# A change to a kernel

A Trainium2 kernel in Tile for eight cores. Each change is traced through the code before it is run; then its result is given, and at the end why.

## The inputs

From the reference program:

~~~python
kernel_name = 'mk_seq_postln_d1_jaxref_r4_c9e7ab'
_drawn_inputs = setup_float32
def setup_float32(seed: int=0):
    np.random.seed(seed)
    _w = jnp.asarray
    def _L0_attn_setup():
        import jax, jax.numpy as jnp
        import numpy as np
        B, T, D_MODEL, D_STATE = (8, 512, 256, 64)
        key = jax.random.key(0)
        ks = jax.random.split(key, 11)
        def lecun(k, shape):
            fan_in = shape[0]
            return jax.random.normal(k, shape, jnp.float32) / jnp.sqrt(jnp.float32(fan_in))
        return {'x': jax.random.normal(ks[0], (B, T, D_MODEL), jnp.float32), 'W_in': lecun(ks[1], (D_MODEL, D_STATE)), 'b_in': jnp.zeros((D_STATE,), jnp.float32), 'W_gate': lecun(ks[2], (D_MODEL, D_MODEL)), 'b_gate': jnp.zeros((D_MODEL,), jnp.float32), 'A': lecun(ks[3], (D_STATE, D_STATE)), 'Bm': lecun(ks[4], (D_STATE, D_STATE)), 'C': lecun(ks[5], (D_MODEL, D_STATE)), 'D': lecun(ks[6], (D_MODEL, D_STATE)), 'W_out': lecun(ks[7], (D_MODEL, D_MODEL)), 'b_out': jnp.zeros((D_MODEL,), jnp.float32)}
    _L0_attn_in = _L0_attn_setup()
    def _L0_ffn_setup():
        import jax, jax.numpy as jnp
        import numpy as np
        def _binarize(w):
            alpha = jax.lax.stop_gradient(jnp.mean(jnp.abs(w), axis=1, keepdims=True))
            bw = alpha * jnp.sign(w)
            return w + jax.lax.stop_gradient(bw - w)
        key = jax.random.key(0)
        k1, k2, k3, k4, k5 = jax.random.split(key, 5)
        D, H = (256, 1024)
        x = jax.random.normal(k1, (64, 196, D), dtype=jnp.float32)
        w1 = jax.random.normal(k2, (H, D), dtype=jnp.float32) * 0.02
        b1 = jax.random.normal(k3, (H,), dtype=jnp.float32) * 0.02
        w2 = jax.random.normal(k4, (D, H), dtype=jnp.float32) * 0.02
        b2 = jax.random.normal(k5, (D,), dtype=jnp.float32) * 0.02
        return {'x': x, 'w1': w1, 'b1': b1, 'w2': w2, 'b2': b2}
    _L0_ffn_in = _L0_ffn_setup()
    _d = {'L0_attn_x': _L0_attn_in['x'], 'L0_attn_W_in': _L0_attn_in['W_in'], 'L0_attn_b_in': _L0_attn_in['b_in'], 'L0_attn_W_gate': _L0_attn_in['W_gate'], 'L0_attn_b_gate': _L0_attn_in['b_gate'], 'L0_attn_A': _L0_attn_in['A'], 'L0_attn_Bm': _L0_attn_in['Bm'], 'L0_attn_C': _L0_attn_in['C'], 'L0_attn_D': _L0_attn_in['D'], 'L0_attn_W_out': _L0_attn_in['W_out'], 'L0_attn_b_out': _L0_attn_in['b_out'], 'L0_ffn_w1': _L0_ffn_in['w1'], 'L0_ffn_b1': _L0_ffn_in['b1'], 'L0_ffn_w2': _L0_ffn_in['w2'], 'L0_ffn_b2': _L0_ffn_in['b2']}
    _x0 = _d['L0_attn_x']
    _d['L0_attn_x'] = jax.random.normal(jax.random.fold_in(jax.random.key(0), 1), (2, 4096, 256), dtype=_x0.dtype)
    del _x0
    return _d
def setup_float32(seed=0):
    import zlib
    import numpy as np
    out = dict(_drawn_inputs(seed))
    spreads = {'L0_attn_b_in': (0.0, 0.52), 'L0_attn_b_gate': (0.0, 0.727), 'L0_attn_b_out': (0.0, 0.1)}
    factors = {'L0_ffn_b1': 8.0, 'L0_ffn_b2': 2.923}
    for name, (base, spread) in spreads.items():
        noise = np.random.default_rng([zlib.crc32(name.encode()), seed]).standard_normal(out[name].shape)
        drawn = base * np.exp(spread * noise) if base else spread * noise
        out[name] = jnp.asarray(drawn.astype(out[name].dtype))
    for name, factor in factors.items():
        out[name] = (out[name] * factor).astype(out[name].dtype)
    return out
def setup_inputs():
    return {k: jnp.asarray(v).astype(jnp.bfloat16) for k, v in setup_float32(0).items()}
~~~

## The kernel

This version passes the check below.

~~~python
import numpy as np
import concourse.bass as bass
import concourse.tile as tile
from concourse import mybir
from concourse.libnrt import PhysicalAddress, logical_to_physical_core_id
from concourse.masks import make_identity
from concourse.replica_groups import get_dma_mask_from_physical
BF = mybir.dt.bfloat16
F16 = mybir.dt.float16
F32 = mybir.dt.float32
AF = mybir.ActivationFunctionType
OP = mybir.AluOpType
AX = mybir.AxisListType
NT = 1024
L = 8
C = 128
HC = 3
WARM = 18
HALF = 64
UC = HALF + HC
EPS = 1e-5
NDUMMY = 10
PIECES = ((0, 1), (1, 3), (3, 5), (5, 7), (7, 8))
def input_shard_spec():
    return {}
def kernel(tc, ins, outs):
    nc = tc.nc
    x = ins["L0_attn_x"]
    xf = x[:, :, :].rearrange("b t d -> (b t) d")
    of = outs[0][:, :, :].rearrange("b t d -> (b t) d")
    pid = nc.sync.partition_id()
    tbl = np.ones((8, 64), np.float32)
    tbl[0] = 0.0
    tbl[4] = 0.0
    mtab = nc.inline_tensor(tbl)
    with tc.sbuf_pool(name="k", bufs=1) as kp, tc.psum_pool(name="ps", bufs=2) as pp, \
            tc.sbuf_pool(name="wk", bufs=4) as wk, tc.manual_schedule():
        body(tc, nc, ins, xf, of, pid, mtab, kp, pp, wk)
def body(tc, nc, ins, xf, of, pid, mtab, kp, pp, wk):
    def rows(nme):
        return ins[nme][:, :].rearrange("(k p) s -> p k s", p=128)
    def sb(shape, name, dt=BF):
        return kp.tile(shape, dt, name=name)
    win = sb([128, 2, 64], "win")
    sab = sb([64, 2, 64], "sab")
    bi = sb([128, 1], "bi")
    nc.scalar.dma_start(out=win[:], in_=rows("L0_attn_W_in"))
    nc.scalar.dma_start(out=sab[:, 0, :], in_=ins["L0_attn_Bm"][:, :])
    nc.scalar.dma_start(out=sab[:, 1, :], in_=ins["L0_attn_A"][:, :])
    for hf in range(2):
        nc.gpsimd.dma_start(out=bi[hf * 64:hf * 64 + 64, :], in_=ins["L0_attn_b_in"][:].unsqueeze(1))
    mask = sb([64, 1], "mask", F32)
    xs = sb([128, L, 256], "xs")
    xh = sb([HC * L, 256], "xh")
    xsrc = xf[bass.ds(pid * NT, NT), :].rearrange("(p j) d -> p j d", p=128)
    hbase = ((pid + 7) % 8) * NT + (NT - HC * L)
    nc.sync.dma_start(out=xs[:, 6:8, :], in_=xsrc[:, 6:8, :])
    nc.sync.dma_start(out=xh[:], in_=xf[bass.ds(hbase, HC * L), :])
    nc.sync.dma_start(out=mask[:], in_=mtab[bass.ds(pid, 1), :].rearrange("o p -> p o"))
    nc.sync.dma_start(out=xs[:, 0:6, :], in_=xsrc[:, 0:6, :])
    wg = sb([128, 2, 256], "wg")
    cdr = sb([128, 2, 2, 64], "cdr")
    wo = sb([128, 2, 256], "wo")
    w1 = sb([128, 8, 256], "w1")
    w2 = sb([128, 2, 1024], "w2")
    nc.sync.dma_start(out=wg[:], in_=rows("L0_attn_W_gate"))
    nc.sync.dma_start(out=cdr[:, 0, :, :], in_=rows("L0_attn_C"))
    nc.sync.dma_start(out=cdr[:, 1, :, :], in_=rows("L0_attn_D"))
    nc.sync.dma_start(out=w1[:], in_=rows("L0_ffn_w1"))
    nc.sync.dma_start(out=wo[:], in_=rows("L0_attn_W_out"))
    nc.sync.dma_start(out=w2[:], in_=rows("L0_ffn_w2"))
    brow = sb([10, 128], "brow")
    vecs = sb([1, 512], "vecs")
    nc.gpsimd.dma_start(out=brow[0:2, :], in_=ins["L0_attn_b_gate"][:].rearrange("(k p) -> k p", p=128))
    nc.gpsimd.dma_start(out=brow[2:10, :], in_=ins["L0_ffn_b1"][:].rearrange("(k p) -> k p", p=128))
    scr = sb([128, 512], "scr")
    nc.vector.memset(scr[:], 0.0)
    ident = sb([128, 128], "ident")
    make_identity(nc, ident[:])
    nc.gpsimd.dma_start(out=vecs[:, 0:256], in_=ins["L0_attn_b_out"][:].unsqueeze(0))
    nc.gpsimd.dma_start(out=vecs[:, 256:512], in_=ins["L0_ffn_b2"][:].unsqueeze(0))
    tiny = sb([128, 8], "tiny", F32)
    nc.scalar.activation(tiny[:, 0:1], scr[:, 0:1], AF.Gelu)
    bd = sb([128, 2, 128], "bd")
    nc.vector.memset(bd[:], 0.0)
    winz = sb([128, 2, 2, 128], "winz")
    nc.vector.memset(winz[:], 0.0)
    cdz = sb([128, 2, 2, 256], "cdz")
    nc.vector.memset(cdz[:], 0.0)
    mhalf = sb([128, 1], "mhalf", F32)
    nc.gpsimd.memset(mhalf[:], -0.5)
    ones = sb([1, 128], "ones")
    nc.gpsimd.memset(ones[:], 1.0)
    for hf in range(2):
        nc.vector.tensor_copy(winz[:, hf, :, hf * 64:hf * 64 + 64], win[:])
    for hf in range(2):
        nc.vector.tensor_copy(bd[hf * 64:hf * 64 + 64, :, hf * 64:hf * 64 + 64], sab[:])
    bi32 = sb([128, 1], "bi32", F32)
    nc.vector.tensor_copy(bi32[:], bi[:])
    nident = sb([128, 128], "nident")
    ident2 = sb([128, 128], "ident2")
    nc.gpsimd.tensor_scalar(nident[:], ident[:], -1.0, None, OP.mult)
    nc.gpsimd.tensor_scalar(ident2[:], ident[:], 2.0, None, OP.mult)
    xT = sb([128, 2, L, C + HC], "xT")
    us = sb([128, L, UC], "us")
    def xtr(a, b, eng1):
        n = b - a
        pt = pp.tile([128, 2, n, 128], BF, name="ptx", tag="pa")
        for k in range(2):
            for j in range(a, b):
                nc.tensor.transpose(pt[:, k, j - a, :], xs[:, j, k * 128:(k + 1) * 128], ident[:])
        nc.vector.tensor_copy(xT[:, 0, a:b, HC:], pt[:, 0])
        if eng1 is nc.scalar:
            nc.scalar.copy(xT[:, 1, a:b, HC:], pt[:, 1])
        else:
            nc.vector.tensor_copy(xT[:, 1, a:b, HC:], pt[:, 1])
    def umm(a, b, tag):
        pu = pp.tile([128, b - a, UC], F32, name="pu", tag=tag, bufs=1)
        for k in range(2):
            for hf in range(2):
                nc.tensor.matmul(pu[:], winz[:, hf, k, :], xT[:, k, a:b, hf * HALF:hf * HALF + UC],
                                 start=(k == 0 and hf == 0), stop=(k == 1 and hf == 1))
        nc.vector.tensor_scalar(us[:, a:b, :], pu[:], bi32[:], None, OP.add)
        nc.vector.tensor_scalar(us[0:64, a:b, 0:HC], us[0:64, a:b, 0:HC], mask[:], None, OP.mult)
    warm = pp.tile([128, 512], F32, name="warm", tag="P3", bufs=1)
    for _ in range(NDUMMY):
        nc.tensor.matmul(warm[:], scr[:, 0:128], scr[:], start=True, stop=True)
    xtr(6, 8, nc.scalar)
    ph = pp.tile([128, 2, HC * L], BF, name="phx", tag="pa")
    for k in range(2):
        nc.tensor.transpose(ph[:, k, :], xh[:, k * 128:(k + 1) * 128], ident[0:HC * L, 0:HC * L])
    nc.vector.tensor_copy(xT[:, :, :, 0:HC], ph[:].rearrange("p k (c j) -> p k j c", j=L))
    umm(6, 8, "P0")
    xtr(0, 3, nc.scalar)
    hw = [sb([128, L, HALF], f"h{q}", F16) for q in range(HC + 1)]
    hm = hw[HC]
    pvs = [None] * (HC + 1)
    START = HC * L - WARM
    def vmm(q):
        j0 = max(0, START - q * L)
        pvs[q] = pp.tile([128, L, HALF], F32, name="pv", tag="pv")
        nc.tensor.matmul(pvs[q][:, j0:, :], bd[:, 0, :], us[:, j0:, q:q + HALF], start=True, stop=False, skip_group_check=True)
    def step(s):
        q, j = s // L, s % L
        if s > START:
            prev = hw[(s - 1) // L][:, (s - 1) % L, :]
            nc.tensor.matmul(pvs[q][:, j, :], bd[:, 1, :], prev, start=False, stop=(j == L - 1), skip_group_check=True)
        nc.scalar.activation(hw[q][:, j, :], pvs[q][:, j, :], AF.Tanh)
    b32 = sb([128, 10], "b32", F32)
    cd = sb([128, 2, 2, 2, 64], "cd")
    woh = sb([128, 2, 256], "woh")
    tg = sb([128, 2, L, C], "tg")
    eq = sb([128, 2, L, C], "eq")
    sw1T = sb([128, 2, 1024], "sw1T")
    bw2T = sb([128, 8, 256], "bw2T")
    s1 = sb([128, 8, 256], "s1")
    s2 = sb([128, 2, 1024], "s2")
    a1 = sb([128, 8], "a1", F32)
    a2 = sb([128, 2, 4], "a2", F32)
    a2s = sb([128, 2], "a2s", F32)
    b2b = sb([128, 256], "b2b", F32)
    Ps = [None] * 4
    def f_bias():
        pbt = pp.tile([128, 10], BF, name="pbt", tag="pa")
        nc.tensor.transpose(pbt[:], brow[:], ident[0:10, 0:10])
        nc.vector.tensor_scalar(b32[:, 0:2], pbt[:, 0:2], 0.5, None, OP.mult)
        nc.vector.tensor_copy(b32[:, 2:10], pbt[:, 2:10])
    def f_cdup():
        for dup in range(2):
            nc.gpsimd.tensor_copy(cd[:, :, :, dup, :], cdr[:])
    def f_cd():
        pc = pp.tile([128, 2, 256], BF, name="pc", tag="pa")
        for i in range(2):
            for m in range(2):
                nc.tensor.transpose(pc[:, i, m * 128:m * 128 + 128], cd[:, i, m, :, :].rearrange("p a s -> p (a s)"), ident[:])
        for hf in range(2):
            nc.vector.tensor_copy(cdz[hf * 64:hf * 64 + 64, :, hf, :], pc[hf * 64:hf * 64 + 64, :, :])
    gt = {}
    def f_gate(g, m, tag):
        gs = slice(g * 4, g * 4 + 4)
        pg = pp.tile([128, 4, C], F32, name="pg", tag=tag, bufs=1)
        for k in range(2):
            nc.tensor.matmul(pg[:], wg[:, k, m * 128:m * 128 + 128], xT[:, k, gs, HC:], start=(k == 0), stop=(k == 1))
        gt[g, m] = pg
    def f_gact(g, m, h):
        js = slice(g * 4 + h * 2, g * 4 + h * 2 + 2)
        nc.scalar.activation(tg[:, m, js, :], gt[g, m][:, h * 2:h * 2 + 2, :], AF.Tanh, bias=b32[:, m:m + 1], scale=0.5)
    def f_pq(g, m):
        gs = slice(g * 4, g * 4 + 4)
        pq = pp.tile([128, 4, C], F32, name="pq", tag="pa")
        nc.tensor.matmul(pq[:], nident[:], xT[:, m, gs, HC:], start=True, stop=False, skip_group_check=True)
        for hf in range(2):
            nc.tensor.matmul(pq[:, :, hf * 64:hf * 64 + 64], cdz[:, 1, hf, m * 128:m * 128 + 128],
                             us[:, gs, HC:], start=False, stop=(hf == 1), skip_group_check=True)
        nc.vector.scalar_tensor_tensor(eq[:, m, gs, :], tg[:, m, gs, :], 1.0, pq[:], OP.add, OP.mult)
    def f_woh():
        nc.vector.tensor_scalar(woh[:], wo[:], 0.5, None, OP.mult)
    def f_P(j):
        if j % 2 == 0:
            Ps[j // 2] = pp.tile([128, 2, 256], F32, name="P", tag=f"P{j // 2}", bufs=1)
        pr = Ps[j // 2][:, j % 2, :]
        nc.tensor.matmul(pr, ones[:], vecs[:, 0:256], start=(j % 2 == 0), stop=False, skip_group_check=True)
        nc.tensor.matmul(pr, ident2[:], xs[:, j, :], start=False, stop=False, skip_group_check=True)
        for k in range(2):
            nc.tensor.matmul(pr, xT[:, k, j, HC:], wo[:, k, :], start=False, stop=False, skip_group_check=True)
        for k in range(2):
            nc.tensor.matmul(pr, eq[:, k, j, :], woh[:, k, :], start=False, stop=False, skip_group_check=True)
    def f_sign1(t):
        nc.scalar.activation(s1[:, t, :], w1[:, t, :], AF.Sign)
    def f_abs1(t):
        nc.vector.tensor_reduce(a1[:, t:t + 1], w1[:, t, :], AX.X, OP.add, apply_absolute_value=True)
    def f_scale1(ts):
        for t in ts:
            nc.vector.tensor_scalar(s1[:, t, :], s1[:, t, :], a1[:, t:t + 1], 1.0 / 256, OP.mult, OP.mult)
    def f_sign2(k, t):
        nc.scalar.activation(s2[:, k, t * 256:t * 256 + 256], w2[:, k, t * 256:t * 256 + 256], AF.Sign)
    def f_abs2(k, t):
        nc.vector.tensor_reduce(a2[:, k, t:t + 1], w2[:, k, t * 256:t * 256 + 256], AX.X, OP.add, apply_absolute_value=True)
    def f_scale2():
        nc.vector.tensor_reduce(a2s[:], a2[:], AX.X, OP.add)
        for k in range(2):
            nc.vector.tensor_scalar(s2[:, k, :], s2[:, k, :], a2s[:, k:k + 1], 1.0 / 1024, OP.mult, OP.mult)
    def f_w1T(k, hh):
        pw = pp.tile([128, 4, 128], BF, name="pw", tag="pa")
        for t in range(4):
            nc.tensor.transpose(pw[:, t, :], s1[:, hh * 4 + t, k * 128:k * 128 + 128], ident[:])
        nc.vector.tensor_copy(sw1T[:, k, hh * 512:hh * 512 + 512].rearrange("p (t f) -> p t f", t=4), pw[:])
    def f_w2T(k, hh):
        pw = pp.tile([128, 4, 128], BF, name="pw", tag="pa")
        for t in range(4):
            nc.tensor.transpose(pw[:, t, :], s2[:, k, (hh * 4 + t) * 128:(hh * 4 + t) * 128 + 128], ident[:])
        nc.vector.tensor_copy(bw2T[:, hh * 4:hh * 4 + 4, k * 128:k * 128 + 128], pw[:])
    def f_b2():
        pb = pp.tile([128, 256], F32, name="pb", tag="pa")
        nc.tensor.matmul(pb[:], ones[:], vecs[:, 256:512], start=True, stop=True)
        nc.vector.tensor_copy(b2b[:], pb[:])
    fill = {s: [] for s in range(START, (HC + 1) * L)}
    def at(s, f, *a):
        fill[START + s].append(lambda: f(*a))
    at(0, umm, 0, 3, "P1")
    at(0, xtr, 3, 6, nc.vector)
    at(1, umm, 3, 6, "P2")
    at(1, f_cdup)
    at(1, vmm, 1)
    at(2, f_bias)
    at(2, f_cd)
    gl = [(0, 0), (0, 1), (1, 0), (1, 1)]
    for i, (g, m) in enumerate(gl):
        at(2 + 2 * i, f_gate, g, m, f"P{i}")
        at(3 + 2 * i, f_gact, g, m, 0)
        at(4 + 2 * i, f_gact, g, m, 1)
        at(5 + 2 * i, f_pq, g, m)
    at(8, vmm, 2)
    at(16, vmm, 3)
    at(8, f_woh)
    for j in range(8):
        at(9 + (j if j < 4 else j), f_P, j)
    for t in range(8):
        at(4 + t, f_abs1, t)
        at(7 + t, f_sign1, t)
    at(11, f_scale1, range(0, 4))
    at(12, f_w1T, 0, 0)
    at(13, f_w1T, 1, 0)
    at(14, f_scale1, range(4, 8))
    at(15, f_w1T, 0, 1)
    at(16, f_w1T, 1, 1)
    for i in range(8):
        at(10 + i, f_sign2, i // 4, i % 4)
        at(10 + i, f_abs2, i // 4, i % 4)
    at(17, f_scale2)
    at(13, f_b2)
    late = [lambda k=k, hh=hh: f_w2T(k, hh) for hh in range(2) for k in range(2)]
    x1 = sb([128, L, 256], "x1")
    x1b = sb([128, L, 256], "x1b")
    x1T = sb([128, 2, L, 128], "x1T")
    evs = [sb([128, 8, (b - a) * 256], f"ev{a}") for a, b in PIECES]
    T = {}
    def stats(src):
        st = wk.tile([128, 6], F32, name="st")
        mv = wk.tile([128, 2], F32, name="mv")
        rs = wk.tile([128, 1], F32, name="rs")
        nc.vector.bn_stats(st[:], src)
        nc.vector.bn_aggr(mv[:], st[:])
        nc.vector.tensor_scalar(rs[:], mv[:, 1:2], EPS, None, OP.add)
        nc.gpsimd.tensor_tensor(rs[:], rs[:], mhalf[:], OP.pow)
        return mv, rs
    def norm(dst, src, mv, rs, eng):
        if eng is nc.vector:
            nc.vector.tensor_scalar(dst, src, mv[:, 0:1], rs[:], OP.subtract, OP.mult)
        else:
            nb = wk.tile([128, 1], F32, name="nb")
            nc.vector.tensor_scalar(nb[:], mv[:, 0:1], rs[:], -1.0, OP.mult, OP.mult)
            nc.scalar.activation(dst, src, AF.Identity, bias=nb[:], scale=rs[:])
    def S1(j):
        pe = pp.tile([128, 2, 128], F32, name="pe", tag="pa")
        for m in range(2):
            for hf in range(2):
                nc.tensor.matmul(pe[:, m, hf * 64:hf * 64 + 64], cdz[:, 0, hf, m * 128:m * 128 + 128],
                                 hm[:, j, :], start=(m == 0 and hf == 0), stop=(m == 1 and hf == 1), skip_group_check=True)
        e = wk.tile([128, 2, 128], BF, name="e")
        nc.vector.scalar_tensor_tensor(e[:], tg[:, :, j, :], 1.0, pe[:], OP.add, OP.mult)
        T["e", j] = e
    def S2(j):
        pr = Ps[j // 2][:, j % 2, :]
        for k in range(2):
            nc.tensor.matmul(pr, T["e", j][:, k, :], woh[:, k, :], start=False, stop=(k == 1), skip_group_check=True)
        T["s1", j] = stats(pr)
    def S3(j):
        norm(x1[:, j, :], Ps[j // 2][:, j % 2, :], *T["s1", j], nc.scalar if j < 4 else nc.vector)
    def S3b(j):
        nc.gpsimd.tensor_tensor(x1b[:, j, :], x1[:, j, :], b2b[:], OP.add)
    def S4(j):
        px = pp.tile([128, 2, 128], BF, name="px", tag="pa")
        for k in range(2):
            nc.tensor.transpose(px[:, k, :], x1[:, j, k * 128:k * 128 + 128], ident[:])
        nc.scalar.copy(x1T[:, :, j, :], px[:])
    def F1(i, t):
        a, b = PIECES[i]
        if t == 0:
            T["ge", i] = wk.tile([128, 8, 2, 128], BF, name="ge", bufs=3)
        ph = pp.tile([128, b - a, 128], F32, name="ph", tag="pv")
        for k in range(2):
            nc.tensor.matmul(ph[:], sw1T[:, k, t * 128:t * 128 + 128], x1T[:, k, a:b, :], start=(k == 0), stop=(k == 1))
        nc.scalar.activation(T["ge", i][:, t, 0:b - a, :], ph[:], AF.Gelu, bias=b32[:, 2 + t:3 + t])
    def F2(i, t):
        a, b = PIECES[i]
        if t == 0:
            T["po", i] = pp.tile([128, 2, 256], F32, name="po", tag=f"P{i % 4}", bufs=1)
            for j in range(a, b):
                nc.tensor.matmul(T["po", i][:, j - a, :], ident[:], x1b[:, j, :], start=(j == a), stop=False, skip_group_check=True)
        for j in range(a, b):
            nc.tensor.matmul(T["po", i][:, j - a, :], T["ge", i][:, t, j - a, :], bw2T[:, t, :],
                             start=False, stop=(t == 7), skip_group_check=True)
    def F3(i):
        a, b = PIECES[i]
        ss = [stats(T["po", i][:, j - a, :]) for j in range(a, b)]
        for j in range(a, b):
            norm(evs[i][:, 0, (j - a) * 256:(j - a) * 256 + 256], T["po", i][:, j - a, :], *ss[j - a], nc.vector)
    root0 = pid == 0
    def send(cc, i):
        a, b = PIECES[i]
        ev = evs[i]
        for arm in tc.SwitchCoreId([mybir.EngineType.Pool], n=128):
            r = arm.logical % 8
            def phys(rank):
                return logical_to_physical_core_id(arm.logical - r + rank, arm.node_id_4)
            root = phys(0)
            pa = PhysicalAddress.from_phys(root)
            if r == 0:
                cc.wait_entry_barrier(synchronizes=[ev[:]])
                tot = sum(bin(get_dma_mask_from_physical(phys(s), root)).count("1") for s in range(1, 8))
                cc.wait_inc(cc.sems[i], tot, acquire=[ev[:]])
            else:
                cc.remote_dma(ev[:, r, :], ev[:, 0, :], remote_sem=cc.sems[i], pid=pa.pnc, routing_id=pa.rid,
                              dma_engine_mask=get_dma_mask_from_physical(int(arm) % 128, root))
        dst = of.rearrange("(s p j) d -> p s (j d)", s=8, p=128)[:, :, a * 256:b * 256]
        nc.sync.dma_start(out=dst, in_=ev[:], cond=root0)
    vmm(0)
    for s in range(START, HC * L):
        step(s)
        for f in fill[s]:
            f()
    NP = len(PIECES)
    with tc.collective(replica_groups=[list(range(8))], shared_outs=[e[:] for e in evs], sems=NP) as cc:
        ffn = []
        for t in range(8):
            ffn.append([("F1", 0, t)])
        for i in range(1, NP):
            for t in range(8):
                ffn.append([("F1", i, t), ("F2", i - 1, t)])
            ffn[-1] += [("F3", i - 1), ("S", i - 1)]
        for t in range(8):
            ffn.append([("F2", NP - 1, t)])
        ffn[-1] += [("F3", NP - 1), ("S", NP - 1)]
        def run(g):
            for it in g:
                if it[0] == "F1":
                    F1(*it[1:])
                elif it[0] == "F2":
                    F2(*it[1:])
                elif it[0] == "F3":
                    F3(it[1])
                else:
                    send(cc, it[1])
        for it in range(0, 12):
            if it < 8:
                step(HC * L + it)
                S1(it)
            if 1 <= it < 9:
                S2(it - 1)
            if it < 4:
                late[it]()
            if 2 <= it < 10:
                S3(it - 2)
            if 3 <= it < 11:
                S4(it - 3)
            if 4 <= it < 12:
                S3b(it - 4)
            if it >= 4:
                for _ in range(4 if it < 6 else 2):
                    run(ffn.pop(0))
        for g in ffn:
            run(g)
~~~

## The check

Each version is built for the chip and then run in the instruction-level simulator with its race detector on. The run must end, and the outputs must be finite and agree with the reference within bounds. A version can fail by a data race, a semaphore race, a deadlock, NaN or inf, wrong values, a read of memory that it has not written, or a refusal by the build. The simulator fills memory that was never written with NaN and refuses most reads of bytes that still belong to an earlier tile. Tile gives a tile its slot at its first write; tiles of one tag take their slots in the order in which the code first writes them, while other ready work may be reordered; a deadlock over slots is found when the kernel is built.

## Change 1, to the kernel above

~~~diff
--- before.py
+++ after.py
@@ -19,8 +19,9 @@
 HALF = 64
 UC = HALF + HC
 EPS = 1e-5
-NDUMMY = 10
-PIECES = ((0, 1), (1, 3), (3, 5), (5, 7), (7, 8))
+BIG = 3e38
+NDUMMY = 6
+PIECES = ((0, 2), (2, 4), (4, 6), (6, 7), (7, 8))
 def input_shard_spec():
     return {}
 def kernel(tc, ins, outs):
@@ -29,7 +30,7 @@
     xf = x[:, :, :].rearrange("b t d -> (b t) d")
     of = outs[0][:, :, :].rearrange("b t d -> (b t) d")
     pid = nc.sync.partition_id()
-    tbl = np.ones((8, 64), np.float32)
+    tbl = np.ones((8, 128), np.float32)
     tbl[0] = 0.0
     tbl[4] = 0.0
     mtab = nc.inline_tensor(tbl)
@@ -42,26 +43,30 @@
     def sb(shape, name, dt=BF):
         return kp.tile(shape, dt, name=name)
     win = sb([128, 2, 64], "win")
-    sab = sb([64, 2, 64], "sab")
-    bi = sb([128, 1], "bi")
+    w1 = sb([128, 8, 256], "w1")
+    bm = sb([64, 64], "bm")
+    am = sb([64, 64], "am")
     nc.scalar.dma_start(out=win[:], in_=rows("L0_attn_W_in"))
-    nc.scalar.dma_start(out=sab[:, 0, :], in_=ins["L0_attn_Bm"][:, :])
-    nc.scalar.dma_start(out=sab[:, 1, :], in_=ins["L0_attn_A"][:, :])
+    nc.scalar.dma_start(out=bm[:], in_=ins["L0_attn_Bm"][:, :])
+    ident = sb([128, 128], "ident")
+    make_identity(nc, ident[:])
+    bsel = sb([128, 2], "bsel")
+    nc.gpsimd.memset(bsel[:], 0.0)
     for hf in range(2):
-        nc.gpsimd.dma_start(out=bi[hf * 64:hf * 64 + 64, :], in_=ins["L0_attn_b_in"][:].unsqueeze(1))
-    mask = sb([64, 1], "mask", F32)
+        nc.gpsimd.dma_start(out=bsel[hf * 64:hf * 64 + 64, hf:hf + 1], in_=ins["L0_attn_b_in"][:].unsqueeze(1))
+    nc.gpsimd.dma_start(out=am[:], in_=ins["L0_attn_A"][:, :])
+    mask = sb([128, 1], "mask", F32)
     xs = sb([128, L, 256], "xs")
     xh = sb([HC * L, 256], "xh")
     xsrc = xf[bass.ds(pid * NT, NT), :].rearrange("(p j) d -> p j d", p=128)
     hbase = ((pid + 7) % 8) * NT + (NT - HC * L)
     nc.sync.dma_start(out=xs[:, 6:8, :], in_=xsrc[:, 6:8, :])
     nc.sync.dma_start(out=xh[:], in_=xf[bass.ds(hbase, HC * L), :])
+    nc.sync.dma_start(out=xs[:, 0:6, :], in_=xsrc[:, 0:6, :])
     nc.sync.dma_start(out=mask[:], in_=mtab[bass.ds(pid, 1), :].rearrange("o p -> p o"))
-    nc.sync.dma_start(out=xs[:, 0:6, :], in_=xsrc[:, 0:6, :])
     wg = sb([128, 2, 256], "wg")
     cdr = sb([128, 2, 2, 64], "cdr")
     wo = sb([128, 2, 256], "wo")
-    w1 = sb([128, 8, 256], "w1")
     w2 = sb([128, 2, 1024], "w2")
     nc.sync.dma_start(out=wg[:], in_=rows("L0_attn_W_gate"))
     nc.sync.dma_start(out=cdr[:, 0, :, :], in_=rows("L0_attn_C"))
@@ -73,47 +78,69 @@
     vecs = sb([1, 512], "vecs")
     nc.gpsimd.dma_start(out=brow[0:2, :], in_=ins["L0_attn_b_gate"][:].rearrange("(k p) -> k p", p=128))
     nc.gpsimd.dma_start(out=brow[2:10, :], in_=ins["L0_ffn_b1"][:].rearrange("(k p) -> k p", p=128))
+    nc.gpsimd.dma_start(out=vecs[:, 0:256], in_=ins["L0_attn_b_out"][:].unsqueeze(0))
+    nc.gpsimd.dma_start(out=vecs[:, 256:512], in_=ins["L0_ffn_b2"][:].unsqueeze(0))
     scr = sb([128, 512], "scr")
     nc.vector.memset(scr[:], 0.0)
-    ident = sb([128, 128], "ident")
-    make_identity(nc, ident[:])
-    nc.gpsimd.dma_start(out=vecs[:, 0:256], in_=ins["L0_attn_b_out"][:].unsqueeze(0))
-    nc.gpsimd.dma_start(out=vecs[:, 256:512], in_=ins["L0_ffn_b2"][:].unsqueeze(0))
     tiny = sb([128, 8], "tiny", F32)
     nc.scalar.activation(tiny[:, 0:1], scr[:, 0:1], AF.Gelu)
     bd = sb([128, 2, 128], "bd")
     nc.vector.memset(bd[:], 0.0)
+    wbz = sb([128, 2, 2, 128], "wbz")
+    nc.vector.memset(wbz[:], 0.0)
+    mrow = sb([2, L, UC], "mrow")
+    nc.vector.memset(mrow[:], 1.0)
+    cdz = sb([128, 2, 2, 256], "cdz")
     winz = sb([128, 2, 2, 128], "winz")
     nc.vector.memset(winz[:], 0.0)
-    cdz = sb([128, 2, 2, 256], "cdz")
-    nc.vector.memset(cdz[:], 0.0)
+    ident2 = sb([128, 128], "ident2")
+    nc.gpsimd.tensor_scalar(ident2[:], ident[:], 2.0, None, OP.mult)
+    ones = sb([1, 128], "ones")
+    nc.vector.memset(ones[:], 1.0)
     mhalf = sb([128, 1], "mhalf", F32)
-    nc.gpsimd.memset(mhalf[:], -0.5)
-    ones = sb([1, 128], "ones")
-    nc.gpsimd.memset(ones[:], 1.0)
+    nc.vector.memset(mhalf[:], -0.5)
+    nc.gpsimd.memset(cdz[:], 0.0)
+    warm = pp.tile([128, 512], F32, name="warm", tag="P3", bufs=1)
+    def dummy(n):
+        for _ in range(n):
+            nc.tensor.matmul(warm[:], scr[:, 0:128], scr[:], start=True, stop=True)
+    dummy(NDUMMY)
+    winT = sb([64, 2, 128], "winT")
+    pw = pp.tile([64, 2, 128], BF, name="pwin", tag="pa")
+    for k in range(2):
+        nc.tensor.transpose(pw[:, k, :], win[:, k, :], ident[:])
+    nc.vector.tensor_copy(winT[:], pw[:])
+    pwb = pp.tile([128, 2, 64], F32, name="pwb", tag="pa")
+    for k in range(2):
+        nc.tensor.matmul(pwb[:, k, :], winT[:, k, :], bm[:], start=(k == 0), stop=(k == 1), skip_group_check=True)
+    for hf in range(2):
+        nc.vector.tensor_copy(wbz[:, hf, :, hf * 64:hf * 64 + 64], pwb[:])
+    for hf in range(2):
+        nc.vector.tensor_copy(bd[hf * 64:hf * 64 + 64, 0, hf * 64:hf * 64 + 64], bm[:])
+    brb = sb([2, 128], "brb")
+    pbb = pp.tile([2, 128], F32, name="pbb", tag="pa")
+    nc.tensor.matmul(pbb[:], bsel[:], bd[:, 0, :], start=True, stop=True)
+    nc.vector.tensor_copy(brb[:], pbb[:])
+    for hf in range(2):
+        nc.vector.tensor_copy(bd[hf * 64:hf * 64 + 64, 1, hf * 64:hf * 64 + 64], am[:])
+    bi32 = sb([128, 1], "bi32", F32)
     for hf in range(2):
         nc.vector.tensor_copy(winz[:, hf, :, hf * 64:hf * 64 + 64], win[:])
-    for hf in range(2):
-        nc.vector.tensor_copy(bd[hf * 64:hf * 64 + 64, :, hf * 64:hf * 64 + 64], sab[:])
-    bi32 = sb([128, 1], "bi32", F32)
-    nc.vector.tensor_copy(bi32[:], bi[:])
-    nident = sb([128, 128], "nident")
-    ident2 = sb([128, 128], "ident2")
-    nc.gpsimd.tensor_scalar(nident[:], ident[:], -1.0, None, OP.mult)
-    nc.gpsimd.tensor_scalar(ident2[:], ident[:], 2.0, None, OP.mult)
+        nc.vector.tensor_copy(bi32[hf * 64:hf * 64 + 64, :], bsel[hf * 64:hf * 64 + 64, hf:hf + 1])
     xT = sb([128, 2, L, C + HC], "xT")
     us = sb([128, L, UC], "us")
-    def xtr(a, b, eng1):
-        n = b - a
-        pt = pp.tile([128, 2, n, 128], BF, name="ptx", tag="pa")
+    hx = {}
+    def xtr_pe(a, b):
+        hx[a] = pp.tile([128, 2, b - a, 128], BF, name="ptx", tag="pa")
         for k in range(2):
             for j in range(a, b):
-                nc.tensor.transpose(pt[:, k, j - a, :], xs[:, j, k * 128:(k + 1) * 128], ident[:])
-        nc.vector.tensor_copy(xT[:, 0, a:b, HC:], pt[:, 0])
-        if eng1 is nc.scalar:
-            nc.scalar.copy(xT[:, 1, a:b, HC:], pt[:, 1])
+                nc.tensor.transpose(hx[a][:, k, j - a, :], xs[:, j, k * 128:(k + 1) * 128], ident[:])
+    def xtr_ev(a, b, split):
+        nc.vector.tensor_copy(xT[:, 0, a:b, HC:], hx[a][:, 0])
+        if split:
+            nc.scalar.copy(xT[:, 1, a:b, HC:], hx[a][:, 1])
         else:
-            nc.vector.tensor_copy(xT[:, 1, a:b, HC:], pt[:, 1])
+            nc.vector.tensor_copy(xT[:, 1, a:b, HC:], hx[a][:, 1])
     def umm(a, b, tag):
         pu = pp.tile([128, b - a, UC], F32, name="pu", tag=tag, bufs=1)
         for k in range(2):
@@ -121,21 +148,21 @@
                 nc.tensor.matmul(pu[:], winz[:, hf, k, :], xT[:, k, a:b, hf * HALF:hf * HALF + UC],
                                  start=(k == 0 and hf == 0), stop=(k == 1 and hf == 1))
         nc.vector.tensor_scalar(us[:, a:b, :], pu[:], bi32[:], None, OP.add)
-        nc.vector.tensor_scalar(us[0:64, a:b, 0:HC], us[0:64, a:b, 0:HC], mask[:], None, OP.mult)
-    warm = pp.tile([128, 512], F32, name="warm", tag="P3", bufs=1)
-    for _ in range(NDUMMY):
-        nc.tensor.matmul(warm[:], scr[:, 0:128], scr[:], start=True, stop=True)
-    xtr(6, 8, nc.scalar)
-    ph = pp.tile([128, 2, HC * L], BF, name="phx", tag="pa")
-    for k in range(2):
-        nc.tensor.transpose(ph[:, k, :], xh[:, k * 128:(k + 1) * 128], ident[0:HC * L, 0:HC * L])
-    nc.vector.tensor_copy(xT[:, :, :, 0:HC], ph[:].rearrange("p k (c j) -> p k j c", j=L))
-    umm(6, 8, "P0")
-    xtr(0, 3, nc.scalar)
+    def umask():
+        nc.vector.tensor_scalar(us[0:64, :, 0:HC], us[0:64, :, 0:HC], mask[0:64, :], None, OP.mult)
     hw = [sb([128, L, HALF], f"h{q}", F16) for q in range(HC + 1)]
     hm = hw[HC]
     pvs = [None] * (HC + 1)
     START = HC * L - WARM
+    def vdir(q, a, b, first):
+        if first:
+            pvs[q] = pp.tile([128, L, HALF], F32, name="pv", tag="pv")
+        o = pvs[q][:, a:b, :]
+        nc.tensor.matmul(o, brb[:], mrow[:, a:b, q:q + HALF], start=first, stop=False, skip_group_check=True)
+        for k in range(2):
+            for hf in range(2):
+                c0 = hf * HALF + q
+                nc.tensor.matmul(o, wbz[:, hf, k, :], xT[:, k, a:b, c0:c0 + HALF], start=False, stop=False, skip_group_check=True)
     def vmm(q):
         j0 = max(0, START - q * L)
         pvs[q] = pp.tile([128, L, HALF], F32, name="pv", tag="pv")
@@ -150,15 +177,17 @@
     cd = sb([128, 2, 2, 2, 64], "cd")
     woh = sb([128, 2, 256], "woh")
     tg = sb([128, 2, L, C], "tg")
-    eq = sb([128, 2, L, C], "eq")
+    qx = sb([128, 2, L, C], "qx")
+    x2b = sb([128, L, 256], "x2b")
     sw1T = sb([128, 2, 1024], "sw1T")
     bw2T = sb([128, 8, 256], "bw2T")
+    junk = sb([128, 256], "junk")
     s1 = sb([128, 8, 256], "s1")
     s2 = sb([128, 2, 1024], "s2")
     a1 = sb([128, 8], "a1", F32)
     a2 = sb([128, 2, 4], "a2", F32)
     a2s = sb([128, 2], "a2s", F32)
-    b2b = sb([128, 256], "b2b", F32)
+    bb = sb([128, 512], "bb", F32)
     Ps = [None] * 4
     def f_bias():
         pbt = pp.tile([128, 10], BF, name="pbt", tag="pa")
@@ -185,41 +214,37 @@
     def f_gact(g, m, h):
         js = slice(g * 4 + h * 2, g * 4 + h * 2 + 2)
         nc.scalar.activation(tg[:, m, js, :], gt[g, m][:, h * 2:h * 2 + 2, :], AF.Tanh, bias=b32[:, m:m + 1], scale=0.5)
-    def f_pq(g, m):
+    tm = sb([128, 2, L, C], "tm")
+    def f_qx(g, m):
         gs = slice(g * 4, g * 4 + 4)
-        pq = pp.tile([128, 4, C], F32, name="pq", tag="pa")
-        nc.tensor.matmul(pq[:], nident[:], xT[:, m, gs, HC:], start=True, stop=False, skip_group_check=True)
-        for hf in range(2):
-            nc.tensor.matmul(pq[:, :, hf * 64:hf * 64 + 64], cdz[:, 1, hf, m * 128:m * 128 + 128],
-                             us[:, gs, HC:], start=False, stop=(hf == 1), skip_group_check=True)
-        nc.vector.scalar_tensor_tensor(eq[:, m, gs, :], tg[:, m, gs, :], 1.0, pq[:], OP.add, OP.mult)
+        nc.vector.tensor_scalar(tm[:, m, gs, :], tg[:, m, gs, :], -1.0, None, OP.add)
+        nc.gpsimd.tensor_tensor(qx[:, m, gs, :], tm[:, m, gs, :], xT[:, m, gs, HC:], OP.mult)
+    def f_x2b(j):
+        nc.gpsimd.tensor_tensor(x2b[:, j, :], xs[:, j, :], bb[:, 0:256], OP.add)
     def f_woh():
         nc.vector.tensor_scalar(woh[:], wo[:], 0.5, None, OP.mult)
-    def f_P(j):
-        if j % 2 == 0:
-            Ps[j // 2] = pp.tile([128, 2, 256], F32, name="P", tag=f"P{j // 2}", bufs=1)
-        pr = Ps[j // 2][:, j % 2, :]
-        nc.tensor.matmul(pr, ones[:], vecs[:, 0:256], start=(j % 2 == 0), stop=False, skip_group_check=True)
-        nc.tensor.matmul(pr, ident2[:], xs[:, j, :], start=False, stop=False, skip_group_check=True)
-        for k in range(2):
-            nc.tensor.matmul(pr, xT[:, k, j, HC:], wo[:, k, :], start=False, stop=False, skip_group_check=True)
-        for k in range(2):
-            nc.tensor.matmul(pr, eq[:, k, j, :], woh[:, k, :], start=False, stop=False, skip_group_check=True)
-    def f_sign1(t):
-        nc.scalar.activation(s1[:, t, :], w1[:, t, :], AF.Sign)
+    def f_P(p):
+        Ps[p] = pp.tile([128, 2, 2, 128], F32, name="P", tag=f"P{p}", bufs=1)
+        for m in range(2):
+            for hf in range(2):
+                nc.tensor.matmul(Ps[p][:, :, m, hf * 64:hf * 64 + 64], cdz[:, 1, hf, m * 128:m * 128 + 128],
+                                 us[:, 2 * p:2 * p + 2, HC:], start=(m == 0 and hf == 0), stop=False, skip_group_check=True)
     def f_abs1(t):
         nc.vector.tensor_reduce(a1[:, t:t + 1], w1[:, t, :], AX.X, OP.add, apply_absolute_value=True)
+    def f_a1():
+        nc.vector.tensor_scalar(a1[:], a1[:], 1.0 / 256, None, OP.mult)
+    def f_sgn(dst, src):
+        nc.vector.tensor_scalar(dst, src, BIG, 1.0, OP.mult, OP.min)
     def f_scale1(ts):
         for t in ts:
-            nc.vector.tensor_scalar(s1[:, t, :], s1[:, t, :], a1[:, t:t + 1], 1.0 / 256, OP.mult, OP.mult)
-    def f_sign2(k, t):
-        nc.scalar.activation(s2[:, k, t * 256:t * 256 + 256], w2[:, k, t * 256:t * 256 + 256], AF.Sign)
+            nc.vector.tensor_scalar(s1[:, t, :], s1[:, t, :], -1.0, a1[:, t:t + 1], OP.max, OP.mult)
     def f_abs2(k, t):
-        nc.vector.tensor_reduce(a2[:, k, t:t + 1], w2[:, k, t * 256:t * 256 + 256], AX.X, OP.add, apply_absolute_value=True)
-    def f_scale2():
+        nc.scalar.activation(junk[:], w2[:, k, t * 256:t * 256 + 256], AF.Abs, accum_out=a2[:, k, t:t + 1])
+    def f_a2():
         nc.vector.tensor_reduce(a2s[:], a2[:], AX.X, OP.add)
-        for k in range(2):
-            nc.vector.tensor_scalar(s2[:, k, :], s2[:, k, :], a2s[:, k:k + 1], 1.0 / 1024, OP.mult, OP.mult)
+        nc.vector.tensor_scalar(a2s[:], a2s[:], 1.0 / 1024, None, OP.mult)
+    def f_scale2(k):
+        nc.vector.tensor_scalar(s2[:, k, :], s2[:, k, :], -1.0, a2s[:, k:k + 1], OP.max, OP.mult)
     def f_w1T(k, hh):
         pw = pp.tile([128, 4, 128], BF, name="pw", tag="pa")
         for t in range(4):
@@ -230,46 +255,52 @@
         for t in range(4):
             nc.tensor.transpose(pw[:, t, :], s2[:, k, (hh * 4 + t) * 128:(hh * 4 + t) * 128 + 128], ident[:])
         nc.vector.tensor_copy(bw2T[:, hh * 4:hh * 4 + 4, k * 128:k * 128 + 128], pw[:])
-    def f_b2():
-        pb = pp.tile([128, 256], F32, name="pb", tag="pa")
-        nc.tensor.matmul(pb[:], ones[:], vecs[:, 256:512], start=True, stop=True)
-        nc.vector.tensor_copy(b2b[:], pb[:])
+    def f_bb():
+        pb = pp.tile([128, 512], F32, name="pb", tag="pa")
+        nc.tensor.matmul(pb[:], ones[:], vecs[:], start=True, stop=True)
+        nc.vector.tensor_scalar(bb[:, 0:256], pb[:, 0:256], 0.5, None, OP.mult)
+        nc.vector.tensor_copy(bb[:, 256:512], pb[:, 256:512])
     fill = {s: [] for s in range(START, (HC + 1) * L)}
     def at(s, f, *a):
         fill[START + s].append(lambda: f(*a))
-    at(0, umm, 0, 3, "P1")
-    at(0, xtr, 3, 6, nc.vector)
-    at(1, umm, 3, 6, "P2")
-    at(1, f_cdup)
-    at(1, vmm, 1)
+    at(0, vdir, 1, 0, 3, False)
+    at(0, xtr_pe, 3, 6)
+    at(0, xtr_ev, 3, 6, False)
+    at(1, vdir, 1, 3, 6, False)
     at(2, f_bias)
-    at(2, f_cd)
+    at(2, f_cdup)
     gl = [(0, 0), (0, 1), (1, 0), (1, 1)]
     for i, (g, m) in enumerate(gl):
-        at(2 + 2 * i, f_gate, g, m, f"P{i}")
-        at(3 + 2 * i, f_gact, g, m, 0)
-        at(4 + 2 * i, f_gact, g, m, 1)
-        at(5 + 2 * i, f_pq, g, m)
+        at((2, 4, 6, 9)[i], f_gate, g, m, ("P3", "P2")[i % 2])
+        at((3, 5, 7, 10)[i], f_gact, g, m, 0)
+        at((4, 6, 8, 11)[i], f_gact, g, m, 1)
+        at((5, 7, 9, 12)[i], f_qx, g, m)
+    at(3, umm, 6, 8, "P0")
+    at(4, f_cd)
+    at(5, umm, 0, 3, "P1")
+    at(6, f_bb)
+    at(7, umm, 3, 6, "P0")
+    at(7, umask)
     at(8, vmm, 2)
-    at(16, vmm, 3)
+    for i in range(4):
+        at(10 + i // 2, f_P, (0, 1, 2, 3)[i])
     at(8, f_woh)
     for j in range(8):
-        at(9 + (j if j < 4 else j), f_P, j)
-    for t in range(8):
-        at(4 + t, f_abs1, t)
-        at(7 + t, f_sign1, t)
-    at(11, f_scale1, range(0, 4))
-    at(12, f_w1T, 0, 0)
-    at(13, f_w1T, 1, 0)
+        at(8 + j, f_x2b, j)
+        at(4 + j, f_abs1, j)
+        at(12 + j, f_abs2, j // 4, j % 4)
+    at(9, f_sgn, s1[:], w1[:])
+    at(12, f_a1)
+    at(12, f_scale1, range(0, 4))
+    at(13, f_w1T, 0, 0)
+    at(14, f_w1T, 1, 0)
     at(14, f_scale1, range(4, 8))
     at(15, f_w1T, 0, 1)
     at(16, f_w1T, 1, 1)
-    for i in range(8):
-        at(10 + i, f_sign2, i // 4, i % 4)
-        at(10 + i, f_abs2, i // 4, i % 4)
-    at(17, f_scale2)
-    at(13, f_b2)
-    late = [lambda k=k, hh=hh: f_w2T(k, hh) for hh in range(2) for k in range(2)]
+    at(16, f_sgn, s2[:], w2[:])
+    at(17, vmm, 3)
+    w2q = [lambda: (f_a2(), f_scale2(0), f_scale2(1))]
+    w2q += [lambda k=k, hh=hh: f_w2T(k, hh) for hh in range(2) for k in range(2)]
     x1 = sb([128, L, 256], "x1")
     x1b = sb([128, L, 256], "x1b")
     x1T = sb([128, 2, L, 128], "x1T")
@@ -292,23 +323,27 @@
             nc.vector.tensor_scalar(nb[:], mv[:, 0:1], rs[:], -1.0, OP.mult, OP.mult)
             nc.scalar.activation(dst, src, AF.Identity, bias=nb[:], scale=rs[:])
     def S1(j):
-        pe = pp.tile([128, 2, 128], F32, name="pe", tag="pa")
+        pe = Ps[j // 2][:, j % 2, :, :]
         for m in range(2):
             for hf in range(2):
                 nc.tensor.matmul(pe[:, m, hf * 64:hf * 64 + 64], cdz[:, 0, hf, m * 128:m * 128 + 128],
-                                 hm[:, j, :], start=(m == 0 and hf == 0), stop=(m == 1 and hf == 1), skip_group_check=True)
+                                 hm[:, j, :], start=False, stop=(m == 1 and hf == 1), skip_group_check=True)
         e = wk.tile([128, 2, 128], BF, name="e")
-        nc.vector.scalar_tensor_tensor(e[:], tg[:, :, j, :], 1.0, pe[:], OP.add, OP.mult)
+        nc.vector.scalar_tensor_tensor(e[:], tg[:, :, j, :], 1.0, pe, OP.add, OP.mult)
+        nc.vector.tensor_tensor(e[:], e[:], qx[:, :, j, :], OP.subtract)
         T["e", j] = e
+    def PR(j):
+        return Ps[j // 2][:, j % 2, :, :].rearrange("p a b -> p (a b)")
     def S2(j):
-        pr = Ps[j // 2][:, j % 2, :]
+        pr = PR(j)
+        nc.tensor.matmul(pr, ident2[:], x2b[:, j, :], start=(j % 2 == 0), stop=False, skip_group_check=True)
         for k in range(2):
             nc.tensor.matmul(pr, T["e", j][:, k, :], woh[:, k, :], start=False, stop=(k == 1), skip_group_check=True)
         T["s1", j] = stats(pr)
     def S3(j):
-        norm(x1[:, j, :], Ps[j // 2][:, j % 2, :], *T["s1", j], nc.scalar if j < 4 else nc.vector)
+        norm(x1[:, j, :], PR(j), *T["s1", j], nc.scalar if j < 4 else nc.vector)
     def S3b(j):
-        nc.gpsimd.tensor_tensor(x1b[:, j, :], x1[:, j, :], b2b[:], OP.add)
+        nc.gpsimd.tensor_tensor(x1b[:, j, :], x1[:, j, :], bb[:, 256:512], OP.add)
     def S4(j):
         px = pp.tile([128, 2, 128], BF, name="px", tag="pa")
         for k in range(2):
@@ -355,16 +390,25 @@
                               dma_engine_mask=get_dma_mask_from_physical(int(arm) % 128, root))
         dst = of.rearrange("(s p j) d -> p s (j d)", s=8, p=128)[:, :, a * 256:b * 256]
         nc.sync.dma_start(out=dst, in_=ev[:], cond=root0)
-    vmm(0)
+    xtr_pe(6, 8)
+    xtr_ev(6, 8, True)
+    phx = pp.tile([128, 2, HC * L], BF, name="phx", tag="pa")
+    for k in range(2):
+        nc.tensor.transpose(phx[:, k, :], xh[:, k * 128:(k + 1) * 128], ident[0:HC * L, 0:HC * L])
+    nc.vector.tensor_scalar(xT[:, :, :, 0:HC], phx[:].rearrange("p k (c j) -> p k j c", j=L), mask[:], None, OP.mult)
+    nc.vector.tensor_scalar(mrow[0:1, :, 0:HC], mrow[0:1, :, 0:HC], mask[0:1, :], None, OP.mult)
+    vdir(0, 6, 8, True)
+    xtr_pe(0, 3)
+    xtr_ev(0, 3, True)
     for s in range(START, HC * L):
         step(s)
+        if s == START:
+            vdir(1, 6, 8, True)
         for f in fill[s]:
             f()
     NP = len(PIECES)
     with tc.collective(replica_groups=[list(range(8))], shared_outs=[e[:] for e in evs], sems=NP) as cc:
-        ffn = []
-        for t in range(8):
-            ffn.append([("F1", 0, t)])
+        ffn = [[("F1", 0, t)] for t in range(8)]
         for i in range(1, NP):
             for t in range(8):
                 ffn.append([("F1", i, t), ("F2", i - 1, t)])
@@ -372,32 +416,43 @@
         for t in range(8):
             ffn.append([("F2", NP - 1, t)])
         ffn[-1] += [("F3", NP - 1), ("S", NP - 1)]
-        def run(g):
-            for it in g:
-                if it[0] == "F1":
-                    F1(*it[1:])
-                elif it[0] == "F2":
-                    F2(*it[1:])
-                elif it[0] == "F3":
-                    F3(it[1])
-                else:
-                    send(cc, it[1])
-        for it in range(0, 12):
-            if it < 8:
-                step(HC * L + it)
-                S1(it)
-            if 1 <= it < 9:
-                S2(it - 1)
-            if it < 4:
-                late[it]()
-            if 2 <= it < 10:
-                S3(it - 2)
-            if 3 <= it < 11:
-                S4(it - 3)
-            if 4 <= it < 12:
-                S3b(it - 4)
-            if it >= 4:
-                for _ in range(4 if it < 6 else 2):
-                    run(ffn.pop(0))
-        for g in ffn:
-            run(g)
+        def run(n):
+            for _ in range(n):
+                for it in ffn.pop(0) if ffn else ():
+                    if it[0] == "F1":
+                        F1(*it[1:])
+                    elif it[0] == "F2":
+                        F2(*it[1:])
+                    elif it[0] == "F3":
+                        F3(it[1])
+                    else:
+                        send(cc, it[1])
+        for p in range(5):
+            a, z = 2 * p, 2 * p - 2
+            if p < 4:
+                step(HC * L + a)
+                if p:
+                    step(HC * L + a + 1)
+            if p:
+                S3(z)
+                S3(z + 1)
+            if p < 4:
+                S1(a)
+                if p == 0:
+                    step(HC * L + a + 1)
+                S1(a + 1)
+            if p:
+                S4(z)
+                S4(z + 1)
+            if p < 4:
+                S2(a)
+                S2(a + 1)
+            if p:
+                S3b(z)
+                S3b(z + 1)
+            for _ in range(2 if p else 1):
+                if w2q:
+                    w2q.pop(0)()
+            run((0, 4, 4, 4, 4)[p])
+        while ffn:
+            run(1)
~~~

### Trace

1. The hunks, in order.
   - Constants: `BIG = 3e38`, six dummies, pieces (0,2),(2,4),(4,6),(6,7),(7,8).
   - `tbl` widens to (8,128) and `mask` to [128,1].
   - `sab` splits into `bm` and `am`. `bi` becomes `bsel`. `ident`, `w1`, `vecs` and `mask` loads move.
   - New `wbz`, `mrow`, `winT`, `brb`, with PSUM tiles `pwin`, `pwb`, `pbb` in tag `pa`.
   - `xtr` splits into `xtr_pe` and `xtr_ev`. `umask` is separate. `vdir` writes tag `pv`.
   - `f_pq` becomes `f_qx` and `f_x2b`. `f_P` now holds D·u in P0 to P3. Sign moves to the Vector engine, and `f_abs2` moves to ScalarE with `accum_out`.
   - The `at` table is renumbered; `late` becomes `w2q`.
   - `S1` and `S2` share `Ps`. The final loop goes in pairs.

2. Pieces: the widths 2+2+2+1+1 still sum to 8, so the `evs` bytes are unchanged. `po` has two rows at most, so one bank. Closed.

3. Setup chain. `win` [128,64] per k transposes to `winT` [64,2,128]. `pwb[:, k]` = winT.T @ bm is [128,64], both k in one bank: start at k=0, and k=1 finds clear bits and overwrites. `bsel` is zeroed, then DMA fills column hf on partitions 64hf to 64hf+63. `bd[:, 0]` is zeroed and filled from `bm` before `pbb`. Row hf of `brb` is therefore b_in@Bm in its own half. GpSimd handles only SBUF here. Each byte has a writer before its read.

4. Does the halo still vanish for pid 0 and 4? `phx` is multiplied by `mask[:]`, and `mrow[0:1, :, 0:HC]` by `mask[0:1, :]`. Row 0 feeds half 0, the only half whose first three columns are halo. `umm` adds the bias back, and `umask` at offset 7 zeroes it before `vmm(2)` at offset 8. The suspicion closes.

5. `pv` slots, two. START = 24 − 18 = 6.
   - `vdir(0, 6, 8, True)` fills columns 6 and 7 for steps 6 and 7.
   - `vdir(1, 6, 8, True)` comes at s=6 in the second slot. Its start clears the bank; 0:3 at offset 0 and 3:6 at offset 1 then overwrite clear bits with `brb` and accumulate. Step 8 (q=1, j=0) comes after.
   - `vmm(2)` at s=14 takes slot 0, whose last reader is step 7. `vmm(3)` at s=23 takes slot 1, last read at s=15. Step 24 follows. No cycle.

6. P tags.
   - P3: warm, gate (0,0) at 2, gate (1,0) at 6, `f_P(3)` at 11. Gate readers end at 4 and 8.
   - P2: gate (0,1) at 4, gate (1,1) at 9. Its last `f_gact` is at 11, appended before `f_P(2)` in the same list.
   - P0: umm(6,8) at 3, umm(3,6) at 7, `f_P(0)` at 10. P1: umm at 5, `f_P(1)` at 10.
   - `po` 0 on P0 first appears in p=3, after S3(0) and S3(1) in p=1.
   The order is free of a wait for a later reader.

7. Written bits in `Ps`. The Trainium skill's PSUM page says that `first_mm` clears bits, not data, over the whole bank. `f_P` starts once and the other three blocks overwrite. `S1(a)` and `S1(a+1)` add with start=False. Then `S2(a)` starts with `ident2`/`x2b`, which clears the odd half's bits; `S1(a+1)` and its read of `pe` stand before it in the code and share the tile. `S2(a+1)` finds clear bits and overwrites. The sums are right.

8. Algebra. e = (tg+1)(Ch+Du) − (tg−1)x, times wo/2, equals sig·y + (1−sig)·x through wo. `ident2`·(x + b/2) gives 2x + b. It matches the old expression.

9. Sign on the Vector engine: w·3e38 is below the bf16 maximum for |w| below 1, `min` 1 follows, and `f_scale1` applies `max` −1 and the scale. `f_sgn(s1)` at 9 and `f_a1` at 12 precede `f_scale1`; abs1 runs at offsets 4 to 11. Finite and written.

10. Who runs each `fill` entry? `fill = {s: [] for s in range(START, (HC + 1) * L)}` has keys 6 to 31, so an offset up to 25 raises no error. The only consumer is `for s in range(START, HC * L): ... for f in fill[s]: f()`, with s = 6 to 23, so offsets 0 to 17. `step` runs no fill, and the pair loop calls `step(HC * L + a)` without touching `fill`.

11. Are any offsets above 17? `at(8 + j, f_x2b, j)` ends at 15, `at(4 + j, f_abs1, j)` at 11, `at(17, vmm, 3)` at 17. `at(12 + j, f_abs2, j // 4, j % 4)` goes over 12 to 19. First trip j=0: offset 12, (0,0), s=18, run. Middle j=4: offset 16, (1,0), s=22, run. j=5: offset 17, (1,1), s=23, run. j=6: offset 18, (1,2), s=24, never run. j=7: offset 19, (1,3), s=25, never run. The old table used `10 + i`, ending at 17.

12. Does anything else write `a2[:, 1, 2:4]`? `a2` is `sb([128, 2, 4], "a2", F32)`, with no memset; its only writer is `accum_out=a2[:, k, t:t + 1]` in `f_abs2`. Its reader is `nc.vector.tensor_reduce(a2s[:], a2[:], AX.X, OP.add)` in `f_a2`, the first entry of `w2q`, popped at p=0. It reads all eight columns, two of them unwritten on every partition.

13. What follows: `a2s[:, 1]` sums two never-written words, `f_scale2(1)` spreads that over `s2[:, 1, :]`, then `bw2T` and every output. The pool has bufs=1 and each name has its own place, so no earlier tile's finite data is counted on. This is independent of schedule.

14. Weighing: slots, bits, algebra and halo close. The dropped `f_abs2(1,2)` and `f_abs2(1,3)` are certain. The expected first failure is the reduction's read of never-written `a2` bytes, which the simulator would show as NaN; the root is the uninitialised read, with NaN in the outputs as the alternative label.

Verdict before the run: it reads memory that it has not written, or goes out of bounds (chance of passing: 3 in 100).

### Result

The version read memory that it had not written, or went out of bounds.

~~~text
concourse.bass_interp.WorkerFailure: Worker process crashed during simulation: 1 (exit code 1), 2 (exit code 1), 3 (exit code 1), 4 (exit code 1), 5 (exit code 1), 6 (exit code 1), 7 (exit code 1), 8 (exit code 1)
Worker 1 raised RuntimeError: Attempt to read data for sbuf tensor a2_215 (id: 52) accessed memory that's partially uninitialized
(The other workers' errors are in this exception's `raised`, and on stderr.)
~~~

## Trying a fix

Steps 10 to 12 already found it: the message's sbuf tensor a2_215 is `a2`, partially uninitialized because the `f_abs2` calls at offsets 18 and 19 never run. Starting at `10 + j` supplies all eight columns by offset 17, before `f_a2`; no other `at` offset exceeds 17.

~~~diff
--- before.py
+++ after.py
@@ -289,5 +289,5 @@
         at(8 + j, f_x2b, j)
         at(4 + j, f_abs1, j)
-        at(12 + j, f_abs2, j // 4, j % 4)
+        at(10 + j, f_abs2, j // 4, j % 4)
     at(9, f_sgn, s1[:], w1[:])
     at(12, f_a1)
~~~

Offsets 10 to 17 are all consumed, so `f_a2` finds every column of `a2` written on all partitions. `f_abs2` needs only `w2` and takes no PSUM slot, so moving it adds no slot wait and no space. What remains is a second fault hidden behind the crash, chiefly extra bf16 rounding through `wbz` and `brb` against the bounds. The slots, written bits and algebra traced above hold, which makes a pass likely. Chance of passing: 90 in 100.

The patched version passed the check.

The pass confirms that `f_abs2` at offsets 10 to 17 gives `f_a2` all of its operands, and that no second fault stopped the check; the patched version was not run on a chip. It is a cure: the two missing sums are computed. It keeps the Vector engine signs and the `accum_out` sums, and gives up only the change's later placement of the `f_abs2` calls. `at` still accepts offsets up to 25, which the code shows as another place to mend.

## Why change 1 failed

The deciding rule comes from the code's loop bounds: an entry of `fill` is emitted only if the loop that drains the lists reaches its key. Before the change all eight `f_abs2` calls stood within that range, and `f_scale2` was appended after them at offset 17.

A chip would be harmed too (not run): by the code, `a2s[:, 1]` would include two words of whatever SBUF held, and that scales `s2[:, 1, :]` and half of `bw2T`.

The trace in hindsight. The forecast was right. Steps 10 to 12 decided it.

Step 13 is right in "every output" but leaves out the route: `f_w2T` with k = 1 writes only `bw2T` columns 128 to 255, so `po` is bad first in half the channels, and the row statistics in `F3` then spoil all 256. Step 1 is false in saying that the `w1` load moves: only the line that declares its tile moves up, while its `dma_start` keeps its place, and `ident` is built, not loaded. Neither slip touches the verdict.

The result settles the open doubt of step 14, NaN against a refused read: the read was refused. The pass of the patched version agrees with steps 4 to 9 on mask, slots, written bits and algebra in the simulator only.

To carry over. When work is queued under computed step offsets, compare the largest offset with the range of the loop that drains the queue, not with the keys the queue accepts, and check that every column a later reduction reads still has an emitted writer.
